# A change to a kernel

A Trainium2 kernel in Tile for eight cores. Each change is traced through the code before it is run; then its result is given, and at the end why.

## The inputs

From the reference program:

~~~python
kernel_name = 'mk_prb_d1_jaxref_r8_5b882e'
~~~

The reference program's inputs, by name, type and shape, before any split over the cores:

~~~text
L0_attn_x: bfloat16 [16, 256, 128]
L0_attn_Wq: bfloat16 [128, 128]
L0_attn_bq: bfloat16 [128]
L0_attn_Wk: bfloat16 [128, 128]
L0_attn_bk: bfloat16 [128]
L0_attn_Wv: bfloat16 [128, 128]
L0_attn_bv: bfloat16 [128]
L0_attn_Wo: bfloat16 [128, 128]
L0_attn_bo: bfloat16 [128]
L0_attn_phase_modulators: bfloat16 [16, 16]
L0_attn_interference_weights: bfloat16 [16]
L0_ffn_gate_w: bfloat16 [8, 128]
L0_ffn_w1: bfloat16 [8, 128, 512]
L0_ffn_b1: bfloat16 [8, 512]
L0_ffn_w2: bfloat16 [8, 512, 128]
L0_ffn_b2: bfloat16 [8, 128]
~~~

## The kernel

This version passes the check below.

~~~python
import itertools
import numpy as np
import concourse.bass as bass
import concourse.tile as tile
from concourse import mybir
from concourse.masks import make_identity
DT = mybir.dt
ALU = mybir.AluOpType
ACT = mybir.ActivationFunctionType
AX = mybir.AxisListType
BF, F32, I32, I16 = DT.bfloat16, DT.float32, DT.int32, DT.int16
ALL = ("core_a", "core_b", "hbm")
NB, SEQ, EMB = 16, 256, 128
NT = NB * SEQ // 128
WL, HD, HPC = 16, 8, 2
NE, DFF, CAP = 8, 512, 640
CB = 8
CT = CB * 2
PIECES = ((0, 0, 2), (0, 2, 8), (1, 0, 8), (0, 8, 16), (1, 8, 14), (1, 14, 16))
SENDS = {3: (0, 8), 4: (8, 14), 5: (14, 16)}
SCALE = 1.0 / float(np.sqrt(HD))
SMAX = 72.0
KERR = 2.7e-18 * 1000000.0
SIDE = {
    (0, 0): "L4 A4 A8 A12", (0, 1): "P0", (0, 2): "Q0", (0, 6): "B4", (0, 7): "X4 B8", (0, 8): "C4 X8", (0, 9): "D4 C8 B12",
    (0, 10): "D8 X12", (0, 11): "C12", (0, 12): "D12",
    (1, 0): "P4 L16", (1, 1): "Q4 P8 M16", (1, 2): "Q8 P12 A16", (1, 3): "Q12 B16 A20", (1, 4): "X16", (1, 5): "C16 B20 A24",
    (1, 6): "D16 X20", (1, 7): "C20 B24 A28", (1, 8): "D20 X24", (1, 9): "C24 B28", (1, 10): "D24 X28", (1, 11): "C28",
    (1, 12): "D28",
    (2, 1): "P16", (2, 2): "Q16 P20", (2, 3): "Q20 P24", (2, 4): "Q24 P28", (2, 5): "Q28",
}
NS = 4
SHIFT = [round(128 * j / NS) for j in range(NS)]
WEIGHT = [round(256 * 2.0 ** (-a / 128)) / 256 for a in SHIFT]
LATE = 2
MOE = (1, 0)
AHEAD = 1000.0
POOL_AHEAD = 3000.0
MARGIN = 2500.0
class Paced:
    def __init__(self, eng, cost):
        self.eng, self.cost, self.t = eng, cost, 0.0
    def __getattr__(self, name):
        call = getattr(self.eng, name)
        def issue(**kw):
            self.t += self.cost(name, kw)
            return call(**kw)
        return issue
def _fast(ap):
    return ap is None or (ap.dtype in (BF, I16) and "PSUM" not in str(ap.space))
def vector_cost(name, kw):
    n = kw["out"].free_size() if "out" in kw else 0
    if name == "bn_stats":
        return 202.0
    if name == "reciprocal":
        return 65.0 + 6.25 * n
    ptr = 60.0 if any(not isinstance(kw.get(z), (int, float, type(None))) for z in ("scalar1", "scalar2", "scalar")) else 0.0
    if name == "tensor_copy":
        return 65.0 + (0.53 if kw["in_"].dtype in (BF, I16) else 1.04) * n
    if name == "tensor_scalar":
        return 65.0 + ptr + (0.294 if _fast(kw["in0"]) else 1.04) * n
    if name == "tensor_tensor":
        return 65.0 + (0.555 if _fast(kw["in0"]) and _fast(kw["in1"]) else 1.04) * n
    return 65.0 + ptr + 1.04 * n
def pool_cost(name, kw):
    n = kw["out"].free_size() if "out" in kw else 64
    if name == "tensor_scalar":
        return (90.0 + 0.93 * n) if n > 200 else 420.0
    if name == "tensor_tensor":
        return 60.0 + 1.95 * n
    return 100.0 + n
def input_shard_spec():
    return {
        "L0_attn_Wq": (None, ALL),
        "L0_attn_Wk": (None, ALL),
        "L0_attn_Wv": (None, ALL),
        "L0_attn_bq": (ALL,),
        "L0_attn_bk": (ALL,),
        "L0_attn_phase_modulators": (None, ALL),
    }
def kernel(tc, ins, outs):
    nc = tc.nc
    ins = {k: v[tuple(slice(None) for _ in v.shape)] for k, v in ins.items()}
    V, G = Paced(nc.vector, vector_cost), Paced(nc.gpsimd, pool_cost)
    S, PE = nc.scalar, nc.tensor
    x = ins["L0_attn_x"]
    out = outs[0][:, :, :]
    groups = [list(range(8))]
    with (
        tc.sbuf_pool(name="const", bufs=1) as cp,
        tc.sbuf_pool(name="work", bufs=2) as wp,
        tc.sbuf_pool(name="epool", bufs=4) as ep,
        tc.sbuf_pool(name="spool", bufs=3) as sp,
        tc.sbuf_pool(name="eoff", bufs=2) as eo,
        tc.sbuf_pool(name="xw", bufs=2) as xw,
        tc.psum_pool(name="ps_s", bufs=2) as ps_s,
        tc.psum_pool(name="ps_pv", bufs=2) as ps_pv,
        tc.psum_pool(name="ps_a", bufs=1) as ps_a,
        tc.psum_pool(name="ps_m", bufs=3) as ps_m,
    ):
        xs = cp.tile([128, NT, EMB], BF, name="xs")
        xv = x.rearrange("b (t p) e -> p (b t) e", p=128)
        wqk = cp.tile([128, 128], BF, name="wqk")
        bqk = cp.tile([128, 1], BF, name="bqk")
        wv = cp.tile([128, HPC * HD], BF, name="wv")
        pm = cp.tile([128, WL, HPC], BF, name="pm")
        iwb = cp.tile([128, WL], BF, name="iwb")
        wst = cp.tile([128, 2, HPC * HD], BF, name="wst")
        xo = cp.tile([128, 4, EMB], BF, name="xo")
        gw = cp.tile([NE, EMB], BF, name="gw")
        b1r = cp.tile([32, 128], BF, name="b1r")
        b2r = cp.tile([NE, EMB], BF, name="b2r")
        bvc = cp.tile([128, 1], BF, name="bvc")
        bor = cp.tile([1, EMB], BF, name="bor")
        wo = cp.tile([128, EMB], BF, name="wo")
        w1s = cp.tile([128, NE, DFF], BF, name="w1s")
        w2s = cp.tile([128, NE, 4, EMB], BF, name="w2s")
        ident = cp.tile([128, 128], BF, name="ident")
        v9 = cp.tile([128, NS, NT, HPC, HD + 1], BF, name="v9")
        hsel = cp.tile([64, HPC], BF, name="hsel")
        cnt = cp.tile([128, NE], F32, name="cnt")
        big = cp.tile([128, 1], F32, name="big")
        flag = cp.tile([1, 1], I32, name="flag")
        nf = WL * HPC
        warm = cp.tile([1, 1], F32, name="warm")
        pmf = cp.tile([128, nf], F32, name="pmf")
        ki = cp.tile([128, nf], I32, name="ki")
        kf = cp.tile([128, nf], F32, name="kf")
        k2 = cp.tile([128, nf], F32, name="k2")
        sn = cp.tile([128, nf], F32, name="sn")
        scl = cp.tile([128, nf], F32, name="scl")
        scb = cp.tile([128, nf], F32, name="scb")
        iw16 = cp.tile([128, WL], F32, name="iw16")
        def rest_of_loads():
            for a, b in ((4, 10), (10, 16), (16, 24), (24, 32)):
                nc.sync.dma_start(out=xs[:, a:b, :], in_=xv[:, a:b, :])
            nc.sync.dma_start(out=gw[:], in_=ins["L0_ffn_gate_w"])
            nc.sync.dma_start(out=b1r[:], in_=ins["L0_ffn_b1"].rearrange("e (j f) -> (e j) f", f=128))
            nc.sync.dma_start(out=b2r[:], in_=ins["L0_ffn_b2"])
            nc.sync.dma_start(out=bvc[:], in_=ins["L0_attn_bv"].unsqueeze(1))
            nc.sync.dma_start(out=bor[:], in_=ins["L0_attn_bo"].unsqueeze(0))
            nc.sync.dma_start(out=wo[:], in_=ins["L0_attn_Wo"])
            nc.sync.dma_start(out=w1s[:], in_=ins["L0_ffn_w1"].rearrange("e d f -> d e f"))
            for e in range(NE):
                nc.sync.dma_start(out=w2s[:, e], in_=ins["L0_ffn_w2"][e].rearrange("(j p) d -> p j d", p=128))
        def constants():
            nc.sync.dma_start(out=xs[:, 0:4, :], in_=xv[:, 0:4, :])
            nc.scalar.dma_start(out=pm[:], in_=ins["L0_attn_phase_modulators"].unsqueeze(0).broadcast_to([128, WL, HPC]))
            for j, nm in enumerate(("L0_attn_Wq", "L0_attn_Wk")):
                nc.sync.dma_start(out=wst[:, j], in_=ins[nm])
            nc.vector.memset(warm[:], 0.0)
            S.activation(out=warm[:], in_=warm[:], func=ACT.Sin)
            nc.vector.memset(bqk[:], 0.0)
            for j, nm in enumerate(("L0_attn_bq", "L0_attn_bk")):
                for h in range(HPC):
                    nc.sync.dma_start(out=bqk[64 * j + 32 * h : 64 * j + 32 * h + HD, :],
                                      in_=ins[nm][h * HD : (h + 1) * HD].unsqueeze(1))
            nc.sync.dma_start(out=wv[:], in_=ins["L0_attn_Wv"])
            nc.sync.dma_start(out=iwb[:], in_=ins["L0_attn_interference_weights"].unsqueeze(0).broadcast_to([128, WL]))
            nc.gpsimd.memset(wqk[:], 0.0)
            make_identity(nc, ident[:])
            G.tensor_copy(out=pmf[:].rearrange("p (h w) -> p w h", h=HPC), in_=pm[:])
            G.tensor_scalar(out=ki[:], in0=pmf[:], scalar1=float(1 / np.pi), scalar2=None, op0=ALU.mult)
            G.tensor_copy(out=kf[:], in_=ki[:])
            for c in (3.140625, float(np.pi - 3.140625)):
                G.tensor_scalar(out=k2[:], in0=kf[:], scalar1=c, scalar2=None, op0=ALU.mult)
                G.tensor_tensor(out=pmf[:], in0=pmf[:], in1=k2[:], op=ALU.subtract)
            S.activation(out=sn[:], in_=pmf[:], func=ACT.Sin)
            S.activation(out=warm[:], in_=warm[:], func=ACT.Exp)
            for j in range(2):
                G.tensor_copy(out=wqk[:, 64 * j : 64 * j + 64].rearrange("p (h c) -> p h c", h=2)[:, :, 0:HD],
                              in_=wst[:, j].rearrange("p (h d) -> p h d", h=HPC))
            G.tensor_tensor(out=sn[:], in0=sn[:], in1=sn[:], op=ALU.mult)
            G.tensor_scalar(out=scl[:], in0=sn[:], scalar1=-SCALE, scalar2=SCALE, op0=ALU.mult, op1=ALU.add)
            G.tensor_scalar(out=scb[:], in0=scl[:], scalar1=float(128.0 / np.log(2.0)), scalar2=None, op0=ALU.mult)
            nc.gpsimd.memset(v9[:, 0], 1.0)
            nc.gpsimd.memset(hsel[:], 0.0)
            for h in range(HPC):
                nc.gpsimd.memset(hsel[32 * h : 32 * h + 32, h : h + 1], 1.0)
            G.tensor_scalar(out=iw16[:], in0=iwb[:], scalar1=1.0 / WL, scalar2=None, op0=ALU.mult)
        def ln_stats(src, n, tag):
            st = wp.tile([128, n, 6], F32, name="st" + tag)
            for t in range(n):
                V.bn_stats(out=st[:, t, :], in_=src[:, t, :])
            yield
            sm = wp.tile([128, n], F32, name="sm" + tag)
            V.tensor_tensor(out=sm[:], in0=st[:, :, 1], in1=st[:, :, 4], op=ALU.add)
            df = wp.tile([128, n], F32, name="df" + tag)
            V.tensor_tensor(out=df[:], in0=st[:, :, 1], in1=st[:, :, 4], op=ALU.subtract)
            vs = wp.tile([128, n], F32, name="vs" + tag)
            V.tensor_tensor(out=vs[:], in0=st[:, :, 2], in1=st[:, :, 5], op=ALU.add)
            V.tensor_tensor(out=df[:], in0=df[:], in1=df[:], op=ALU.mult)
            V.scalar_tensor_tensor(out=vs[:], in0=df[:], scalar=32.0, in1=vs[:], op0=ALU.mult, op1=ALU.add)
            V.tensor_scalar(out=vs[:], in0=vs[:], scalar1=1.0 / 128, scalar2=1e-5, op0=ALU.mult, op1=ALU.add)
            yi = wp.tile([128, n], I32, name="yi" + tag)
            V.tensor_scalar(out=yi[:], in0=vs[:].bitcast(I32), scalar1=1, scalar2=None, op0=ALU.arith_shift_right)
            V.tensor_scalar(out=yi[:], in0=yi[:], scalar1=-1.0, scalar2=float(0x5F3759DF), op0=ALU.mult, op1=ALU.add)
            rs = wp.tile([128, n], F32, name="rs" + tag)
            y = yi[:].bitcast(F32)
            for it in range(3):
                t = wp.tile([128, n], F32, name="nt" + tag)
                V.scalar_tensor_tensor(out=t[:], in0=y, scalar=-0.5, in1=y, op0=ALU.mult, op1=ALU.mult)
                V.tensor_tensor(out=t[:], in0=t[:], in1=vs[:], op=ALU.mult)
                V.scalar_tensor_tensor(out=rs[:], in0=t[:], scalar=1.5, in1=y, op0=ALU.add, op1=ALU.mult)
                y = rs[:]
            nm = wp.tile([128, n], F32, name="nm" + tag)
            V.scalar_tensor_tensor(out=nm[:], in0=sm[:], scalar=-0.5, in1=rs[:], op0=ALU.mult, op1=ALU.mult)
            yield sm, rs, nm
        traced = set()
        qT = cp.tile([64, NT * 128], BF, name="qT")
        kT = cp.tile([64, NT * 128], BF, name="kT")
        ssb = {}
        traced = set()
        st = {}
        def scores(g, h):
            st["ps", g] = []
            for b in (g // 2, g // 2 + 1):
                ps = ps_s.tile([128, 2, SEQ], F32, name="ps")
                for kt in range(2):
                    PE.matmul(ps[:, kt], lhsT=kT[32 * h : 32 * h + HD, (2 * b + kt) * 128 : (2 * b + kt + 1) * 128],
                              rhs=qT[32 * h : 32 * h + HD, b * SEQ : (b + 1) * SEQ], start=True, stop=True)
                st["ps", g].append(ps)
        def scores_out(g, h, first=False):
            for b, ps in zip((g // 2, g // 2 + 1), st["ps", g]):
                key = (h, b // CB)
                if key not in ssb:
                    ssb[key] = sp.tile([128, CB, 2, SEQ], F32, name="s")
                if first:
                    V.tensor_copy(out=ssb[key][:, b % CB, 0], in_=ps[:, 0])
                    S.copy(out=ssb[key][:, b % CB, 1], in_=ps[:, 1])
                else:
                    V.tensor_copy(out=ssb[key][:, b % CB], in_=ps[:])
                traced.add((h, b))
        def stage(kind, g, first=False):
            if kind == "L":
                n = {0: 4, 4: 12, 16: 16}[g]
                it = ln_stats(xs[:, g : g + n, :], n, f"_{g}")
                st["ln"] = it if g == 16 else list(it)[-1]
                st["g0"] = g
                if g == 16:
                    next(it)
            elif kind == "M":
                st["ln"] = list(st["ln"])[-1]
            elif kind == "A":
                _, rs, nm = st["ln"]
                xn = st["xn", g] = wp.tile([128, 4, EMB], BF, name="xn")
                for t in range(4):
                    i = g - st["g0"] + t
                    if first and t % 2:
                        S.activation(out=xn[:, t, :], in_=xs[:, g + t, :], func=ACT.Identity, scale=rs[:, i : i + 1],
                                     bias=nm[:, i : i + 1])
                    else:
                        (V if first else G).tensor_scalar(out=xn[:, t, :], in0=xs[:, g + t, :], scalar1=rs[:, i : i + 1],
                                                          scalar2=nm[:, i : i + 1], op0=ALU.mult, op1=ALU.add)
            elif kind == "B":
                pt = st["pt", g] = ps_m.tile([128, 512], BF, name="mm")
                for t in range(4):
                    PE.transpose(pt[:, 128 * t : 128 * t + 128], st["xn", g][:, t, :], ident[:])
            elif kind == "X":
                xnT = st["xnT", g] = wp.tile([128, 512], BF, name="xnT")
                V.tensor_copy(out=xnT[:], in_=st["pt", g][:])
                pq = st["pq", g] = ps_m.tile([128, 512], F32, name="mm")
                PE.matmul(pq[:], lhsT=wqk[:], rhs=xnT[:], start=True, stop=True)
            elif kind == "C":
                pq = st["pq", g]
                for o in ((0, 256), (256, 512)) if first else ((0, 512),):
                    cols = slice(g * 128 + o[0], g * 128 + o[1])
                    V.tensor_scalar(out=qT[:, cols], in0=pq[0:64, o[0] : o[1]], scalar1=bqk[0:64, :], scalar2=None, op0=ALU.add)
                    if first:
                        S.activation(out=kT[:, cols], in_=pq[64:128, o[0] : o[1]], func=ACT.Identity, bias=bqk[64:128, :])
                    else:
                        V.tensor_scalar(out=kT[:, cols], in0=pq[64:128, :], scalar1=bqk[64:128, :], scalar2=None, op0=ALU.add)
                scores(g, 0)
                pvv = st["pvv", g] = ps_m.tile([128, 4, HPC, HD], F32, name="mm")
                for t in range(4):
                    PE.matmul(pvv[:, t], lhsT=st["xnT", g][:, t * 128 : (t + 1) * 128], rhs=wv[:], start=True, stop=True)
            elif kind == "D":
                scores_out(g, 0, first)
                V.tensor_copy(out=v9[:, 0, g : g + 4, :, 0:HD], in_=st["pvv", g][:])
                if g % 16 == 12:
                    for j in range(1, NS):
                        G.tensor_scalar(out=v9[:, j, g - 12 : g + 4], in0=v9[:, 0, g - 12 : g + 4], scalar1=WEIGHT[j],
                                        scalar2=0.0, op0=ALU.mult, op1=ALU.add)
            elif kind == "P":
                scores(g, 1)
            elif kind == "Q":
                scores_out(g, 1)
        nrm = cp.tile([128, NT, 2, HPC], F32, name="nrm")
        def norms(g):
            cols = slice(g * 128, g * 128 + 512)
            sq = cp.tile([64, 2, 512], BF, name="sq")
            V.tensor_tensor(out=sq[:, 0], in0=qT[:, cols], in1=qT[:, cols], op=ALU.mult)
            V.tensor_tensor(out=sq[:, 1], in0=kT[:, cols], in1=kT[:, cols], op=ALU.mult)
            yield
            pn = ps_m.tile([128, 4, 2, HPC], F32, name="mm")
            for t in range(4):
                for j in range(2):
                    PE.matmul(pn[:, t, j], lhsT=sq[:, j, 128 * t : 128 * t + 128], rhs=hsel[:], start=True, stop=True)
            yield
            V.tensor_copy(out=nrm[:, g : g + 4], in_=pn[:])
        def check_range():
            nb16 = cp.tile([128, NT * 2 * HPC], BF, name="nb16")
            V.tensor_scalar(out=nb16[:], in0=nrm[:].rearrange("p t j h -> p (t j h)"), scalar1=1.01, scalar2=None, op0=ALU.mult)
            yield
            pn = ps_m.tile([128, 128], BF, name="mm")
            PE.transpose(pn[:], nb16[:], ident[:])
            yield
            nmx = cp.tile([128, 1], BF, name="nmx")
            V.tensor_reduce(out=nmx[:], in_=pn[:], axis=AX.X, op=ALU.max)
            yield
            pr1 = ps_m.tile([1, 128], BF, name="mm")
            PE.transpose(pr1[:], nmx[:], ident[:])
            yield
            bm = cp.tile([1, NB, 2, HPC], F32, name="bm")
            pv4 = pr1[:].rearrange("p (b t j) -> p b t j", b=NB, t=2)
            row = cp.tile([1, NB, 2, 2 * HPC], F32, name="nrow")
            V.tensor_copy(out=row[:], in_=pv4)
            V.tensor_tensor(out=bm[:].rearrange("p b j h -> p b (j h)"), in0=row[:, :, 0], in1=row[:, :, 1], op=ALU.max)
            bp = cp.tile([1, NB, HPC], F32, name="bp")
            V.tensor_tensor(out=bp[:], in0=bm[:, :, 0], in1=bm[:, :, 1], op=ALU.mult)
            ok = cp.tile([1, NB, HPC], F32, name="okr")
            V.tensor_scalar(out=ok[:], in0=bp[:], scalar1=(SMAX / SCALE) ** 2, scalar2=None, op0=ALU.is_le)
            okm = cp.tile([1, 1], F32, name="okm")
            V.tensor_reduce(out=okm[:], in_=ok[:].rearrange("p b h -> p (b h)"), axis=AX.X, op=ALU.min)
            nc.vector.memset(big[:], 0.0)
            V.tensor_scalar(out=big[0:1, :], in0=okm[:], scalar1=-1.0, scalar2=1.0, op0=ALU.mult, op1=ALU.add)
        base = cp.tile([128, 4, EMB], BF, name="base")
        base_all = cp.tile([128, 8, 4, EMB], BF, name="base_all")
        def moe():
            onesb = cp.tile([128, 128], BF, name="onesb")
            nc.gpsimd.memset(onesb[:], 1.0)
            tri = cp.tile([128, 128], BF, name="tri")
            nc.gpsimd.memset(tri[:], 1.0)
            nc.gpsimd.affine_select(out=tri[:], in_=tri[:], compare_op=ALU.is_ge, fill=0.0, base=0,
                            pattern=[[1, 128]], channel_multiplier=-1)
            lt = cp.tile([128, 8, 8], F32, name="lt")
            nc.gpsimd.memset(lt[:], 1.0)
            nc.gpsimd.affine_select(out=lt[:], in_=lt[:], compare_op=ALU.is_gt, fill=0.0, base=0,
                            pattern=[[1, 8], [-1, 8]], channel_multiplier=0)
            sel = cp.tile([128, 8], F32, name="sel")
            G.tensor_copy(out=sel[:].unsqueeze(1), in_=lt[:, bass.ds(pid, 1), :])
            ewt = cp.tile([128, NE], F32, name="ewt")
            nc.gpsimd.iota(ewt[:], pattern=[[-1, NE]], base=NE, channel_multiplier=0, allow_small_or_imprecise_dtypes=True)
            siw = cp.tile([128, 1], F32, name="siw")
            V.tensor_reduce(out=siw[:], in_=iw16[:], axis=AX.X, op=ALU.add)
            sm, rs, nm = list(ln_stats(xo[:], 4, "_o"))[-1]
            xno = wp.tile([128, 4, EMB], BF, name="xn")
            for t in range(4):
                G.tensor_scalar(out=xno[:, t, :], in0=xo[:, t, :], scalar1=rs[:, t : t + 1],
                                scalar2=nm[:, t : t + 1], op0=ALU.mult, op1=ALU.add)
            yield
            pg = ps_m.tile([128, 512], BF, name="mm")
            PE.transpose(pg[:, 0:NE], gw[:], ident[0:NE, 0:NE])
            PE.transpose(pg[:, 128:160], b1r[:], ident[0:32, 0:32])
            gT = cp.tile([128, NE], BF, name="gT")
            V.tensor_copy(out=gT[:], in_=pg[:, 0:NE])
            b1s = cp.tile([128, 32], F32, name="b1s")
            V.tensor_copy(out=b1s[:], in_=pg[:, 128:160])
            pt = ps_m.tile([128, 512], BF, name="mm")
            for t in range(4):
                PE.transpose(pt[:, 128 * t : 128 * t + 128], xo[:, t, :], ident[:])
            xoT = wp.tile([128, 512], BF, name="xnT")
            V.tensor_copy(out=xoT[:], in_=pt[:])
            pt2 = ps_m.tile([128, 512], BF, name="mm")
            for t in range(4):
                PE.transpose(pt2[:, 128 * t : 128 * t + 128], xno[:, t, :], ident[:])
            xnoT = wp.tile([128, 512], BF, name="xnT")
            V.tensor_copy(out=xnoT[:], in_=pt2[:])
            yield
            pl = ps_m.tile([128, 5, NE], F32, name="mm")
            for t in range(4):
                PE.matmul(pl[:, t], lhsT=xoT[:, 128 * t : 128 * t + 128], rhs=gT[:], start=True, stop=True)
            PE.matmul(pl[:, 4], lhsT=onesb[:], rhs=gT[:], start=True, stop=True)
            gs = cp.tile([128, NE], F32, name="gs")
            V.tensor_scalar(out=gs[:], in0=pl[:, 4], scalar1=-0.5, scalar2=None, op0=ALU.mult)
            lgt = cp.tile([128, 4, NE], F32, name="lgt")
            for t in range(4):
                V.scalar_tensor_tensor(out=lgt[:, t], in0=gs[:], scalar=sm[:, t : t + 1], in1=pl[:, t], op0=ALU.mult, op1=ALU.add)
            V.tensor_tensor(out=lgt[:], in0=lgt[:], in1=rs[:].unsqueeze(2).broadcast_to([128, 4, NE]), op=ALU.mult)
            mx = cp.tile([128, 4], F32, name="mx")
            V.tensor_reduce(out=mx[:], in_=lgt[:], axis=AX.X, op=ALU.max)
            V.tensor_tensor(out=lgt[:], in0=lgt[:], in1=mx[:].unsqueeze(2).broadcast_to([128, 4, NE]), op=ALU.subtract)
            mk = cp.tile([128, 4, NE], F32, name="mk")
            V.scalar_tensor_tensor(out=mk[:], in0=lgt[:], scalar=0.0, in1=ewt[:].unsqueeze(1).broadcast_to([128, 4, NE]),
                                   op0=ALU.is_equal, op1=ALU.mult)
            fm = cp.tile([128, 4], F32, name="fm")
            V.tensor_reduce(out=fm[:], in_=mk[:], axis=AX.X, op=ALU.max)
            mkb = cp.tile([128, 4, NE], BF, name="mkb")
            V.tensor_tensor(out=mkb[:], in0=mk[:], in1=fm[:].unsqueeze(2).broadcast_to([128, 4, NE]), op=ALU.is_equal)
            for _ in range(3):
                yield
            ex = cp.tile([128, 4, NE], F32, name="ex")
            S.activation(out=ex[:], in_=lgt[:], func=ACT.Exp)
            zz = cp.tile([128, 4], F32, name="zz")
            V.tensor_reduce(out=zz[:], in_=ex[:], axis=AX.X, op=ALU.add)
            pr = cp.tile([128, 4], F32, name="pr")
            V.reciprocal(out=pr[:], in_=zz[:])
            yield
            pc = ps_m.tile([128, 5, NE], F32, name="mm")
            for t in range(4):
                PE.matmul(pc[:, 4], lhsT=onesb[:], rhs=mkb[:, t], start=(t == 0), stop=(t == 3))
            for t in range(4):
                for t2 in range(t + 1):
                    PE.matmul(pc[:, t], lhsT=(tri if t2 == t else onesb)[:], rhs=mkb[:, t2], start=(t2 == 0), stop=(t2 == t))
            V.tensor_copy(out=cnt[:], in_=pc[:, 4])
            rk = cp.tile([128, 4, NE], F32, name="rk")
            V.tensor_copy(out=rk[:], in_=pc[:, 0:4])
            cnt_all = cp.tile([128, 8, NE], F32, name="cnt_all")
            with tc.collective(replica_groups=groups, shared_outs=[cnt_all[:]], sems=1) as cc:
                inc = cc.remote_dma_broadcast_einops(cnt_all[:], cnt[:], remote_sem=cc.sems[0], repeat="R p f -> S p R f")
                cc.wait_inc(cc.sems[0], inc, acquire=[cnt_all[:]])
            yield
            off = cp.tile([128, 8, NE], F32, name="off")
            for _ in range(3):
                yield
            V.tensor_tensor(out=off[:], in0=cnt_all[:], in1=sel[:].unsqueeze(2).broadcast_to([128, 8, NE]), op=ALU.mult)
            offs = cp.tile([128, NE], F32, name="offs")
            V.tensor_reduce(out=offs[:], in_=off[:].rearrange("p r e -> p e r"), axis=AX.X, op=ALU.add)
            V.tensor_tensor(out=rk[:], in0=rk[:], in1=offs[:].unsqueeze(1).broadcast_to([128, 4, NE]), op=ALU.add)
            gate = cp.tile([128, 4, NE], F32, name="gate")
            V.scalar_tensor_tensor(out=gate[:], in0=rk[:], scalar=CAP + 0.5, in1=mkb[:], op0=ALU.is_lt, op1=ALU.mult)
            V.tensor_tensor(out=gate[:], in0=gate[:], in1=pr[:].unsqueeze(2).broadcast_to([128, 4, NE]), op=ALU.mult)
            gateb = cp.tile([128, 4, NE], BF, name="gateb")
            V.tensor_copy(out=gateb[:], in_=gate[:])
            pgt = ps_m.tile([NE, 512], BF, name="mm")
            for t in range(4):
                PE.transpose(pgt[:, 128 * t : 128 * t + 128], gateb[:, t], ident[:])
            bvr = cp.tile([128, 128], BF, name="bvr")
            V.tensor_scalar(out=bvr[:], in0=onesb[:], scalar1=bvc[:], scalar2=None, op0=ALU.mult)
            pb = ps_m.tile([128, 2, EMB], F32, name="mm")
            PE.matmul(pb[:, 0], lhsT=bvr[:], rhs=wo[:], start=True, stop=True)
            PE.matmul(pb[:, 1], lhsT=onesb[0:1, :], rhs=bor[:], start=True, stop=True)
            crow = cp.tile([128, EMB], F32, name="crow")
            V.tensor_scalar(out=crow[:], in0=pb[:, 0], scalar1=siw[:], scalar2=None, op0=ALU.mult)
            V.tensor_tensor(out=crow[:], in0=crow[:], in1=pb[:, 1], op=ALU.add)
            gateT = cp.tile([NE, 512], BF, name="gateT")
            V.tensor_copy(out=gateT[:], in_=pgt[:])
            yield
            pb2 = ps_m.tile([128, 4, EMB], F32, name="mm")
            for t in range(4):
                PE.matmul(pb2[:, t], lhsT=gateT[:, 128 * t : 128 * t + 128], rhs=b2r[:], start=True, stop=True)
            acc = cp.tile([128, 4, EMB], F32, name="macc")
            G.tensor_tensor(out=acc[:], in0=xo[:], in1=crow[:].unsqueeze(1).broadcast_to([128, 4, EMB]), op=ALU.add)
            yield
            V.tensor_tensor(out=acc[:], in0=pb2[:], in1=acc[:], op=ALU.add)
            st["experts"] = True
            for e in range(NE):
                hts = []
                def hidden(j):
                    ph = ps_m.tile([128, 512], F32, name="mm")
                    PE.matmul(ph[:], lhsT=w1s[:, e, 128 * j : 128 * j + 128], rhs=xnoT[:], start=True, stop=True)
                    return j, ph
                def relu(j, ph):
                    ht = cp.tile([128, 512], BF, name=f"ht{j}")
                    V.tensor_scalar(out=ht[:], in0=ph[:], scalar1=b1s[:, 4 * e + j : 4 * e + j + 1], scalar2=0.0,
                                    op0=ALU.add, op1=ALU.max)
                    hts.append(ht)
                two = [hidden(0), hidden(1)]
                yield True
                for z in two:
                    relu(*z)
                two = [hidden(2), hidden(3)]
                yield True
                for z in two:
                    relu(*z)
                py = ps_m.tile([128, 4, EMB], F32, name="mm")
                for t in range(4):
                    for j in range(4):
                        PE.matmul(py[:, t], lhsT=hts[j][:, 128 * t : 128 * t + 128], rhs=w2s[:, e, j], start=(j == 0),
                                  stop=(j == 3))
                yield True
                ge = cp.tile([128, 4, EMB], F32, name="ge")
                V.tensor_tensor(out=ge[:], in0=py[:], in1=gate[:, :, e : e + 1].broadcast_to([128, 4, EMB]), op=ALU.mult)
                G.tensor_tensor(out=(base if e == NE - 1 else acc)[:], in0=ge[:], in1=acc[:], op=ALU.add)
            yield
            with tc.collective(replica_groups=groups, shared_outs=[base_all[:]], sems=1) as cc:
                inc = cc.remote_dma_broadcast_einops(base_all[:], base[:], remote_sem=cc.sems[0], repeat="R p t f -> S p R t f")
                cc.wait_inc(cc.sems[0], inc, acquire=[base_all[:]])
            st["moe"] = act + 9000.0
            yield
        def guard():
            steps = [norms(g) for g in range(0, NT, 4)]
            for i in range(len(steps) + 2):
                for z in steps[max(0, i - 2) : i + 1]:
                    next(z, None)
                yield
            for _ in check_range():
                yield
            every = cp.tile([128, 8], F32, name="every")
            with tc.collective(replica_groups=groups, shared_outs=[every[:]], sems=1) as cc:
                inc = cc.remote_dma_broadcast_einops(every[:].unsqueeze(2), big[:], remote_sem=cc.sems[0], repeat="R p f -> S p R f")
                cc.wait_inc(cc.sems[0], inc, acquire=[every[:]])
            for _ in range(4):
                yield
            V.tensor_reduce(out=flag[:], in_=every[0:1, :], axis=AX.X, op=ALU.max)
        comb = cp.tile([128, NT, HPC, HD], BF, name="comb")
        ov = out.rearrange("b (t p) e -> p (b t) e", p=128)
        bav = base_all[:].rearrange("p r t e -> p (r t) e")
        def finish(b0, b1):
            n = 2 * (b1 - b0)
            cTA = cp.tile([128, 2, CT * 128], BF, name="xs")
            cT, cA = cTA[0:16, 0, 0 : n * 128], cTA[:, 1, 0 : n * 128]
            pts = []
            for g in range(0, n + 4, 4):
                if g < n:
                    pt = ps_m.tile([16, 512], BF, name="mm")
                    for t in range(4):
                        PE.transpose(pt[:, 128 * t : 128 * t + 128], comb[:, 2 * b0 + g + t].rearrange("p h d -> p (h d)"), ident[:])
                    pts.append((g, pt))
                if g:
                    g2, pt = pts.pop(0)
                    V.tensor_copy(out=cT[:, g2 * 128 : (g2 + 4) * 128], in_=pt[:])
                    yield
            with tc.collective(replica_groups=groups, shared_outs=[cA], sems=1) as cc:
                inc = cc.remote_dma_broadcast_einops(cA, cT, remote_sem=cc.sems[0], repeat="R p f -> S (R p) f")
                cc.wait_inc(cc.sems[0], inc, acquire=[cA])
            for _ in range(5):
                yield
            while not st.get("moe") or (act < st["moe"] and cur < len(PIECES)):
                yield
            pos = []
            for g in range(0, n + 4, 4):
                if g < n:
                    po = ps_m.tile([128, 4, EMB], F32, name="mm")
                    for t in range(4):
                        PE.matmul(po[:, t], lhsT=cA[:, (g + t) * 128 : (g + t + 1) * 128], rhs=wo[:], start=True, stop=True)
                    pos.append((g, po))
                if g:
                    g2, po = pos.pop(0)
                    ot = wp.tile([128, 4, EMB], BF, name="xn")
                    V.tensor_tensor(out=ot[:], in0=po[:], in1=bav[:, 2 * b0 + g2 : 2 * b0 + g2 + 4, :], op=ALU.add)
                    nc.sync.dma_start(out=ov[:, 2 * b0 + g2 : 2 * b0 + g2 + 4, :], in_=ot[:])
                    yield
        ET = mybir.EngineType
        with tc.manual_schedule(engines={ET.DVE, ET.Pool, ET.Activation, ET.PE, ET.SP}):
            constants()
            stage("L", 0)
            rest_of_loads()
            for kind in "ABXCD":
                stage(kind, 0, True)
            pid = nc.gpsimd.partition_id()
            nc.gpsimd.dma_start(out=xo[:], in_=x[bass.ds(pid * 2, 2), :, :].rearrange("b (t p) e -> p (b t) e", p=128))
        tc.no_sync_barrier()
        order = tc.manual_schedule(engines={ET.PE})
        mit, git, fit = moe(), guard(), iter(())
        unit = [187.0 + 0.833 * (b1 - b0) * 2 * SEQ for _, b0, b1 in PIECES]
        lo, hi = [0] * len(PIECES), [WL] * len(PIECES)
        made, prepared = [], []
        held = 0
        cur, act = 0, 0.0
        def choose():
            t = max(V.t, G.t, act)
            for i in range(max(cur, 1), min(cur + 2, len(PIECES))):
                h, b0, b1 = PIECES[i]
                nw = CB // (b1 - b0)
                if not all((h, b) in traced for b in range(b0, b1)) or hi[i] - lo[i] < 2 or nw > 1:
                    continue
                need = 2.0 * nw * (b1 - b0) * 2 * SEQ + MARGIN
                if i > cur or t + need < act + (hi[i] - lo[i] - 1 - nw) * unit[i]:
                    return i, nw
            return None
        def begin():
            nonlocal held
            pick = choose() if held < 2 else None
            if pick is None:
                return False
            i, nw = pick
            h, b0, b1 = PIECES[i]
            nb = b1 - b0
            hi[i] -= nw
            held += 1
            E = eo.tile([128, CB, 2, SEQ], BF, name="Eo")
            for z in range(nw):
                col = h * WL + hi[i] + z
                G.tensor_scalar(out=E[:, z * nb : (z + 1) * nb].bitcast(I16), in0=ssb[(h, b0 // CB)][:, b0 % CB : b0 % CB + nb],
                                scalar1=scb[:, col : col + 1], scalar2=127.0 * 128.0, op0=ALU.mult, op1=ALU.add)
            made.append((i, list(range(hi[i], hi[i] + nw)), E, nw * nb // 2, G.t))
            return True
        def prepare(until):
            if not made or prepared or made[0][-1] + 1500.0 > until:
                return False
            i, ws, E, hb, t = made.pop(0)
            V.t = max(V.t, t)
            halves = []
            for c in (0, hb):
                n = E[:, c : c + hb]
                forms = [n]
                for j in range(1, NS):
                    e = xw.tile([128, CB // 2, 2, SEQ], BF, name=f"e{j}")[:, 0:hb]
                    eng = G if j == NS - 1 and G.t < V.t - 500.0 else V
                    eng.tensor_scalar(out=e.bitcast(I16), in0=n.bitcast(I16), scalar1=1.0, scalar2=float(SHIFT[j]),
                                      op0=ALU.mult, op1=ALU.add)
                    forms.append(e)
                halves.append(forms)
            prepared.append((i, ws, halves, hb, max(V.t, eng.t)))
            return True
        def accumulate(accp, p, gn, n2, k0):
            for z in range(gn):
                PE.matmul(accp, lhsT=ident[:], rhs=p[:, z * n2 : (z + 1) * n2].rearrange("p t d -> p (t d)"),
                          start=(k0 + z == 0), stop=(k0 + z == WL - 1))
        def piece_done(i, accp):
            nonlocal fit
            h, b0, b1 = PIECES[i]
            V.tensor_copy(out=comb[:, 2 * b0 : 2 * b1, h, :], in_=accp.rearrange("p (t d) -> p t d", d=HD))
            if i in SENDS:
                fit = itertools.chain(fit, finish(*SENDS[i]))
        norms_due, sums, pv, npv, nslot, pet = [], [], None, 0, 0, 0.0
        V.t = G.t = 0.0
        for cur, (h, b0, b1) in enumerate(PIECES):
            if cur == 1:
                order.__enter__()
            nb = b1 - b0
            n2 = 2 * nb
            gsz = min(8, 512 // (n2 * 9))
            accp = ps_a.tile([128, CT * HD], F32, name="accp")[:, 0 : n2 * HD]
            s_ap = ssb[(h, b0 // CB)][:, b0 % CB : b0 % CB + nb]
            group = []
            def slot(k, w, forms):
                nonlocal pv, npv, nslot, pet
                nslot += 1
                for z in SIDE.get((cur, k), "").split():
                    stage(z[0], int(z[1:]))
                pet += (850.0 if len(forms(0)) == 1 else 3350.0) * nb / CB + 350.0
                pet += 450.0 * len(SIDE.get((cur, k), "").split())
                if (cur, k) >= MOE and (nslot % 3 or "experts" not in st):
                    if next(mit, None):
                        pet += 1200.0
                if (cur, k) >= (2, 7) and nslot % 2 == 0:
                    next(git, None)
                next(fit, None)
                j = k % gsz
                gn = min(gsz, WL - (k - j))
                if j == 0:
                    while sum(z[1] is not None for z in norms_due) >= 2:
                        normalise()
                    npv += 1
                    if cur >= 3 and npv % 2:
                        pv = ps_s.tile([128, gn * n2, HD + 1], F32, name="ps")
                    else:
                        pv = ps_pv.tile([128, gn * n2, HD + 1], F32, name="pv")
                    group.clear()
                group.append(w)
                for b in range(nb):
                    es = forms(b)
                    for qt in range(2):
                        for f, e in enumerate(es):
                            for kt in range(2):
                                PE.matmul(pv[:, j * n2 + 2 * b + qt], lhsT=e[:, kt, 128 * qt : 128 * qt + 128],
                                          rhs=v9[:, f, 2 * (b0 + b) + kt, h, :], start=(f == 0 and kt == 0),
                                          stop=(f == len(es) - 1 and kt == 1))
                while sums and sums[0][0] <= nslot and sums[0][1] <= act:
                    _, _, fn, *args = sums.pop(0)
                    fn(*args)
                if j == gn - 1:
                    norms_due.append((act + 50.0 * n2 + 200.0, pv, gn, n2, accp, list(group), k - j))
                    if k == WL - 1:
                        norms_due.append((act, None, cur, accp))
            def normalise():
                _, pv, *args = norms_due.pop(0)
                if pv is None:
                    sums.append((nslot + LATE, V.t + 1500.0, piece_done, *args))
                    return
                gn, n2, accp, ws, k0 = args
                r = wp.tile([128, 56], F32, name="r")[:, 0 : gn * n2]
                V.reciprocal(out=r, in_=pv[:, :, HD])
                if gn > 1 and ws == list(range(ws[0], ws[0] + gn)):
                    V.tensor_tensor(out=r.rearrange("p (w t) -> p w t", w=gn), in0=r.rearrange("p (w t) -> p w t", w=gn),
                                    in1=iw16[:, ws[0] : ws[0] + gn].unsqueeze(2).broadcast_to([128, gn, n2]), op=ALU.mult)
                else:
                    for z, w in enumerate(ws):
                        V.tensor_scalar(out=r[:, z * n2 : (z + 1) * n2], in0=r[:, z * n2 : (z + 1) * n2],
                                        scalar1=iw16[:, w : w + 1], scalar2=None, op0=ALU.mult)
                p = wp.tile([128, 56, HD], BF, name=f"p{k0 // 3 % 2}")[:, 0 : gn * n2]
                V.tensor_tensor(out=p, in0=pv[:, :, 0:HD], in1=r.unsqueeze(2).broadcast_to([128, gn * n2, HD]), op=ALU.mult)
                sums.append((nslot + LATE, V.t + 1500.0, accumulate, accp, p, gn, n2, k0))
            def pace(until):
                while True:
                    if norms_due and norms_due[0][0] <= V.t:
                        normalise()
                    elif V.t >= until:
                        break
                    elif not prepare(until):
                        if norms_due and norms_due[0][0] <= until:
                            V.t = norms_due[0][0]
                        else:
                            break
                while G.t < act + POOL_AHEAD and begin():
                    pass
            k = 0
            while k < WL:
                if lo[cur] < hi[cur]:
                    w = lo[cur]
                    lo[cur] += 1
                    if nb > CB // 2 or w % (CB // nb) == 0:
                        whole = ep.tile([128, CB, 2, SEQ], BF, name="E")
                    E = whole[:, 0:nb] if nb > CB // 2 else whole[:, w * nb % CB : w * nb % CB + nb]
                    S.activation(out=E, in_=s_ap, func=ACT.Exp, scale=scl[:, h * WL + w : h * WL + w + 1])
                    V.t, G.t, pet = max(V.t, act), max(G.t, act), max(pet, act)
                    act += unit[cur]
                    slot(k, w, lambda b: [E[:, b]])
                    k += 1
                    pace(act + AHEAD)
                elif not prepared:
                    assert prepare(1e12)
                while prepared and prepared[0][0] == cur and (prepared[0][-1] + MARGIN < act and pet < act or lo[cur] == hi[cur]):
                    _, ws, halves, hb, _ = prepared[0]
                    z = len(ws) - 1
                    slot(k, ws.pop(), lambda b: [e[:, (z * nb + b) % hb] for e in halves[(z * nb + b) // hb]])
                    k += 1
                    if not ws:
                        prepared.pop(0)
                        held -= 1
                        pace(act + AHEAD)
                    if nb < CB // 2:
                        break
        cur = len(PIECES)
        while norms_due or sums:
            if norms_due:
                normalise()
            while sums:
                _, _, fn, *args = sums.pop(0)
                fn(*args)
        for _ in itertools.chain(mit, git, fit):
            pass
        order.__exit__(None, None, None)
        fv = nc.values_load(flag[0:1, 0:1], min_val=0, max_val=1)
        with tc.If(fv != 0):
            with tc.For_i(0, NB, 1) as b:
                zs = cp.tile([128, HPC, 2, SEQ], F32, name="w2s")
                zqk = cp.tile([HD, HPC, 2, SEQ], BF, name="w1s")
                sb, ac = {}, {}
                for h in range(HPC):
                    zq, zk = zqk[:, h, 0], zqk[:, h, 1]
                    V.tensor_copy(out=zq, in_=qT[32 * h : 32 * h + HD, bass.ds(b * SEQ, SEQ)])
                    V.tensor_copy(out=zk, in_=kT[32 * h : 32 * h + HD, bass.ds(b * SEQ, SEQ)])
                    for qt in range(2):
                        ps = ps_s.tile([128, 2, SEQ], F32, name="ps")
                        PE.matmul(ps[:, 0], lhsT=zq[:, 128 * qt : 128 * qt + 128], rhs=zk, start=True, stop=True)
                        sb[h, qt] = zs[:, h, qt]
                        V.tensor_copy(out=sb[h, qt], in_=ps[:, 0])
                        ac[h, qt] = cp.tile([128, HD], F32, name=f"za{h}{qt}")
                        nc.vector.memset(ac[h, qt][:], 0.0)
                with tc.For_i(0, WL, 1) as w:
                    for h in range(HPC):
                        for qt in range(2):
                            def zt(name, dt=F32, n=SEQ):
                                return (cp if name[0] in "gh" else wp).tile([128, n], dt, name=name)
                            t, u, kq = zt("ge"), zt("ht0"), zt("ht1", I32)
                            V.tensor_scalar(out=t[:], in0=sb[h, qt], scalar1=scl[:, bass.ds(w + h * WL, 1)], scalar2=None, op0=ALU.mult)
                            V.tensor_tensor(out=u[:], in0=t[:], in1=t[:], op=ALU.mult)
                            V.tensor_scalar(out=u[:], in0=u[:], scalar1=KERR, scalar2=None, op0=ALU.mult)
                            V.tensor_scalar(out=kq[:], in0=u[:], scalar1=float(0.5 / np.pi), scalar2=None, op0=ALU.mult)
                            kf2 = zt("ht2")
                            V.tensor_copy(out=kf2[:], in_=kq[:])
                            for c in (6.28125, float(2 * np.pi - 6.28125)):
                                V.scalar_tensor_tensor(out=u[:], in0=kf2[:], scalar=-c, in1=u[:], op0=ALU.mult, op1=ALU.add)
                            S.activation(out=u[:], in_=u[:], func=ACT.Sin, scale=0.5)
                            V.tensor_tensor(out=u[:], in0=u[:], in1=u[:], op=ALU.mult)
                            V.tensor_scalar(out=u[:], in0=u[:], scalar1=-2.0, scalar2=1.0, op0=ALU.mult, op1=ALU.add)
                            V.tensor_tensor(out=t[:], in0=t[:], in1=u[:], op=ALU.mult)
                            mxw = zt("r", F32, 1)
                            V.tensor_reduce(out=mxw[:], in_=t[:], axis=AX.X, op=ALU.max)
                            V.tensor_scalar(out=mxw[:], in0=mxw[:], scalar1=-1.0, scalar2=None, op0=ALU.mult)
                            e = zt("ht3", BF)
                            S.activation(out=e[:], in_=t[:], func=ACT.Exp, bias=mxw[:])
                            pe2 = ps_m.tile([128, 2, 128], BF, name="mm")
                            for kt in range(2):
                                PE.transpose(pe2[:, kt], e[:, 128 * kt : 128 * kt + 128], ident[:])
                            eT = wp.tile([128, 2, 128], BF, name="p0")
                            V.tensor_copy(out=eT[:], in_=pe2[:])
                            pvz = ps_pv.tile([128, HD + 1], F32, name="pv")
                            for kt in range(2):
                                PE.matmul(pvz[:], lhsT=eT[:, kt], rhs=v9[:, 0, bass.ds(b * 2 + kt, 1), h, :], start=(kt == 0), stop=(kt == 1))
                            rz = zt("r", F32, 1)
                            V.reciprocal(out=rz[:], in_=pvz[:, HD : HD + 1])
                            V.tensor_tensor(out=rz[:], in0=rz[:], in1=iw16[:, bass.ds(w, 1)], op=ALU.mult)
                            V.scalar_tensor_tensor(out=ac[h, qt][:], in0=pvz[:, 0:HD], scalar=rz[:], in1=ac[h, qt][:],
                                                   op0=ALU.mult, op1=ALU.add)
                for h in range(HPC):
                    for qt in range(2):
                        V.tensor_copy(out=comb[:, bass.ds(b * 2 + qt, 1), h, :], in_=ac[h, qt][:].unsqueeze(1))
            for z in ((0, 8), (8, 16)):
                for _ in finish(*z):
                    pass
~~~

## The check

Each version is built for the chip and then run in the instruction-level simulator with its race detector on. The run must end, and the outputs must be finite and agree with the reference within bounds. A version can fail by a data race, a semaphore race, a deadlock, NaN or inf, wrong values, a read of memory that it has not written, or a refusal by the build. The simulator fills memory that was never written with NaN and refuses most reads of bytes that still belong to an earlier tile. Tile gives a tile its slot at its first write; tiles of one tag take their slots in the order in which the code first writes them, while other ready work may be reordered; a deadlock over slots is found when the kernel is built. The race detector takes semaphore waits and drains, with what follows from them, as order. Queue order serves between TensorE's matmuls and transposes, except in the row-tile case below; on another engine it does not order a compute instruction's write after an earlier compute instruction's read, whatever the distance. It also counts as data races, when nothing orders them, two engines on one PSUM bank and 32-partition quadrant, reads included; two matmuls from different row tiles of one tiling mode into one bank and quadrant; and two Pool instructions in which different Q7 cores both read or both write the same 16 partitions, the cores being counted from each operand's start partition. A wait on an engine's compute instruction covers its earlier compute instructions. Most reads of SBUF or PSUM bytes last written under another tensor's name are refused, padding included.

## Change 1, to the kernel above

~~~diff
--- before.py
+++ after.py
@@ -16,24 +16,23 @@
 NE, DFF, CAP = 8, 512, 640
 CB = 8
 CT = CB * 2
-PIECES = ((0, 0, 2), (0, 2, 8), (1, 0, 8), (0, 8, 16), (1, 8, 14), (1, 14, 16))
-SENDS = {3: (0, 8), 4: (8, 14), 5: (14, 16)}
+PIECES = ((0, 0, 2), (1, 0, 2), (0, 2, 8), (1, 2, 8), (0, 8, 16), (1, 8, 14), (1, 14, 16))
+SENDS = {4: (0, 8), 5: (8, 14), 6: (14, 16)}
 SCALE = 1.0 / float(np.sqrt(HD))
 SMAX = 72.0
 KERR = 2.7e-18 * 1000000.0
 SIDE = {
-    (0, 0): "L4 A4 A8 A12", (0, 1): "P0", (0, 2): "Q0", (0, 6): "B4", (0, 7): "X4 B8", (0, 8): "C4 X8", (0, 9): "D4 C8 B12",
-    (0, 10): "D8 X12", (0, 11): "C12", (0, 12): "D12",
-    (1, 0): "P4 L16", (1, 1): "Q4 P8 M16", (1, 2): "Q8 P12 A16", (1, 3): "Q12 B16 A20", (1, 4): "X16", (1, 5): "C16 B20 A24",
-    (1, 6): "D16 X20", (1, 7): "C20 B24 A28", (1, 8): "D20 X24", (1, 9): "C24 B28", (1, 10): "D24 X28", (1, 11): "C28",
-    (1, 12): "D28",
-    (2, 1): "P16", (2, 2): "Q16 P20", (2, 3): "Q20 P24", (2, 4): "Q24 P28", (2, 5): "Q28",
+    (0, 0): "L4 A4 A8 A12", (0, 1): "P0", (0, 2): "Q0", (0, 6): "B4", (0, 8): "X4 B8", (0, 10): "C4 X8", (0, 12): "D4 C8 B12",
+    (0, 14): "D8 X12", (1, 0): "C12", (1, 2): "D12", (1, 6): "P4", (1, 8): "Q4 P8 L16", (1, 12): "Q8 P12",
+    (2, 0): "Q12 M16", (2, 3): "A16", (2, 4): "B16 A20", (2, 5): "X16", (2, 6): "C16 B20 A24", (2, 7): "D16 X20",
+    (2, 8): "C20 B24 A28", (2, 9): "D20 X24", (2, 10): "C24 B28", (2, 11): "D24 X28", (2, 12): "C28", (2, 13): "D28",
+    (3, 1): "P16", (3, 2): "Q16 P20", (3, 3): "Q20 P24", (3, 4): "Q24 P28", (3, 5): "Q28",
 }
 NS = 4
 SHIFT = [round(128 * j / NS) for j in range(NS)]
 WEIGHT = [round(256 * 2.0 ** (-a / 128)) / 256 for a in SHIFT]
 LATE = 2
-MOE = (1, 0)
+MOE = (2, 0)
 AHEAD = 1000.0
 POOL_AHEAD = 3000.0
 MARGIN = 2500.0
@@ -550,7 +549,7 @@
         cur, act = 0, 0.0
         def choose():
             t = max(V.t, G.t, act)
-            for i in range(max(cur, 1), min(cur + 2, len(PIECES))):
+            for i in range(cur, min(cur + 2, len(PIECES))):
                 h, b0, b1 = PIECES[i]
                 nw = CB // (b1 - b0)
                 if not all((h, b) in traced for b in range(b0, b1)) or hi[i] - lo[i] < 2 or nw > 1:
@@ -607,7 +606,7 @@
         norms_due, sums, pv, npv, nslot, pet = [], [], None, 0, 0, 0.0
         V.t = G.t = 0.0
         for cur, (h, b0, b1) in enumerate(PIECES):
-            if cur == 1:
+            if cur == 2:
                 order.__enter__()
             nb = b1 - b0
             n2 = 2 * nb
@@ -625,7 +624,7 @@
                 if (cur, k) >= MOE and (nslot % 3 or "experts" not in st):
                     if next(mit, None):
                         pet += 1200.0
-                if (cur, k) >= (2, 7) and nslot % 2 == 0:
+                if (cur, k) >= (3, 7) and nslot % 2 == 0:
                     next(git, None)
                 next(fit, None)
                 j = k % gsz
@@ -634,7 +633,7 @@
                     while sum(z[1] is not None for z in norms_due) >= 2:
                         normalise()
                     npv += 1
-                    if cur >= 3 and npv % 2:
+                    if cur >= 4 and npv % 2:
                         pv = ps_s.tile([128, gn * n2, HD + 1], F32, name="ps")
                     else:
                         pv = ps_pv.tile([128, gn * n2, HD + 1], F32, name="pv")
~~~

### Trace

1. The hunks in order.
   - `PIECES` goes from six entries to seven. The first six head-1 batches split into `(1, 0, 2)` and `(1, 2, 8)`, and `SENDS` keys become 4, 5, 6. This touches `ssb`, `accp`, `pv`, `comb`.
   - `SIDE` is respaced, touching tags `ps`, `mm`, `xn`, `xnT`, `s`.
   - `MOE` moves to (2, 0).
   - `choose` starts at `cur` instead of `max(cur, 1)`.
   - `order.__enter__()` moves to `cur == 2`, so TensorE is unpinned through pieces 0 and 1.
   - The guard starts at (3, 7), and `ps_s` serves as pv from `cur >= 4`.

2. Coverage and first reads of scores. Piece 1 evaluates `ssb[(1, 0)]` at its start; Q0 at (0,2) created it and wrote batches 0 and 1. Piece 2 needs head 0, batches 2..7: D4 (0,12), D8 (0,14), D12 (1,2). Piece 3 needs Q4 (1,8), Q8 (1,12), Q12 (2,0). Piece 4 needs D16, D20, D24, D28, the last at (2,13). Pieces 5 and 6 need Q16..Q28, ending (3,5). Each k from 0 to 15 reaches `slot` once, so no SIDE entry is skipped. All are written before use.

3. Tag `s` has 3 buffers and four keys: (0,0), (1,0), (0,1) at D16 and (1,1) at Q16 in (3,2). The fourth takes the buffer of (0,0), last read by piece 2, including its Pool offload. Piece 2 is traced whole before (3,2), so this closes.

4. `v9`. Piece 1 reads form 0, batches 0..1, head 1, written by D0 for both heads. The weighted forms for batches 0..7 come from D12 at (1,2). `choose` can pick piece 2 only after all its batches are in `traced`, which D12 completes, and the forms are read in piece 2. Batches 8..15 get theirs at (2,13), before piece 4.

5. Does `range(cur, ...)` let piece 0 or 1 be offloaded? For width 2, `nw = 8 // 2 = 4`, and `nw > 1` continues. For widths 6 and 8, `nw` is 1. Could a piece cur+1 item get ahead of a cur item and stall the `prepared` loop? `t` never falls, while `act + (hi - lo - 1 - nw) * unit` is constant over ScalarE slots and drops when `hi` drops. A refusal of cur is therefore permanent, and the list stays in piece order. `held < 2` still bounds `Eo`.

6. Tag `ps`, 2 buffers, two tiles per `scores`. The sequence is C0 D0 P0 Q0 C4 D4 C8 D8 C12 D12 P4 Q4 P8 Q8 P12 Q12 C16 D16 ... P28 Q28. At (0,12) D4 precedes C8; at (1,8) Q4 precedes P8. Every pair is read before the next is written. Heads 0 and 1 use row tiles 0 and 32, but a buffer changes head only behind VectorE/ScalarE reads that Tile waits on. pv enters `ps_s` only after Q28.

7. Tags `xn` and `xnT`, 2 buffers each. A4, A8 and A12 precede B4 in the code, but Pool and TensorE are unpinned there, and B4 depends only on A4. B12 is at (0,12). The MoE's `xno` comes at (2,0) and is transposed at (2,1). A16 is at (2,3), A20 follows B16, A24 follows B20, A28 follows B24. For `xnT`, `xnoT` holds one buffer through the experts, so X20 must follow C16: X16 (2,5), C16 (2,6), X20 (2,7), C20 (2,8), X24, C24, X28, C28. One buffer is enough.

8. Tag `mm`, 3 buffers. In pieces 0 and 1 the live count stays at two or below: after (0,8) pq4 and pt8, after (0,10) pvv4 and pq8. The MoE takes one step per slot through (2,14), so (2,k) runs step k+1 for k up to 14. Step 7 at (2,6) adds `pc` to pvv16 and pt20: three. Step 11 falls at (2,10), after "C24 B28": pvv24 and pt28 are live, then `pgt` and `pb` are written before either is read. That is four tiles for three buffers. Before the change step 11 met "D24 X28", leaving only pq28, so this is a new squeeze.

9. Does that squeeze deadlock? TensorE is pinned there: pgt transposes, then the `pb` matmul, which needs a buffer. The reader of pgt is `V.tensor_copy(out=gateT[:], in_=pgt[:])`; it depends on the transposes alone. `order` pins only `ET.PE`, so VectorE may run that copy ahead of the `crow` operations waiting on `pb`. The copy of pvv24 in D24 and the pt28 copy in X28 are likewise ready from earlier TensorE work. Three buffers can be released without anything behind `pb`. No cycle; it costs only time.

10. Step 13 at (2,12): C28 leaves pvv28. `pb2` is read before `hidden(0)` and `hidden(1)`, so three are live. D28 frees pvv28 at (2,13). From (3,7) the guard holds one `pn` across yields beside two hidden tiles: three, and the relus depend on nothing later on TensorE.

11. TensorE unpinned in piece 1: can two pv accumulation groups in one bank interleave, so that a second `start` clears the first's bits? The Trainium skill states that a flagged first matmul clears the whole bank's bits over its quadrants. With one form, each group is kt 0 then kt 1, both reading the same E slice and a `v9` block already written in D0. Neither becomes ready ahead of the other, and two TensorE instructions on one bank of one tile keep the code's order in the queue under Tile, so each group stays whole. `accp` holds a single group whose writes overlap, which orders them. It has one buffer, and `piece_done` is queued before the next piece's first `accumulate`.

12. Tag p0: `k0 // 3 % 2` is 0 for k0 = 0 and 8, so pieces 0 and 1 write four p0 tiles through two buffers. The third needs the first's accumulate, queued about a piece earlier. By the kernel's own V.t and act estimates, piece 1's first accumulate lands near (1,11). Its buffer is wanted again only after (2,3). Piece 1's second lands near (2,1) and its buffer is wanted around (2,12).

13. Layer-norm state: L16 at (1,8) sets `g0` to 16 and no A stage uses the old value afterwards. M16 at (2,0) finishes the generator before A16.

14. Sends: `(0, 8)` follows piece 4, with pieces 0..3 filling both heads. `(8, 14)` follows pieces 4 and 5, `(14, 16)` pieces 4 and 6. The xs-tag reuse in `finish` follows A28. `npv` is 2+2+4+4 = 12 at piece 4, as before at piece 3.

15. No write is missing and no new operand form appears. The riskiest new access is the fourth `mm` tile at (2,10), closed by the unpinned `gateT` copy that frees pgt. A smaller risk is the free TensorE order in piece 1, closed by the code's order that matmuls into one bank of one tile keep. The forecast is a pass, with a slot deadlock the leading alternative.

Verdict before the run: it passes the check (chance of passing: 77 in 100).

### Result

The version passed the check.

## Why change 1 passed

A near version deadlocked:

~~~text
concourse.bass_interp.DeadlockException: Deadlock detected!
Tile sq_2374 (needed by I-2375, InstTensorTensor from kernel.py::46) is waiting for a slot of tag 'sq' (without tag= or offset=, a tile's tag is its name) of pool 'const' (bufs=1); all of that tag's slots are held by sq_2294.
Tile xnT_1090 (needed by I-1091, InstTensorCopy from kernel.py::46) is waiting for a slot of tag 'xnT' (without tag= or offset=, a tile's tag is its name) of pool 'work' (bufs=2); all of that tag's slots are held by xnT_972, xnT_979.
[cut]
~~~

From that version to this one:

~~~diff
--- before.py
+++ after.py
@@ -25,6 +25,6 @@
     (0, 0): "L4 A4 A8 A12", (0, 1): "P0", (0, 2): "Q0", (0, 6): "B4", (0, 8): "X4 B8", (0, 10): "C4 X8", (0, 12): "D4 C8 B12",
     (0, 14): "D8 X12", (1, 0): "C12", (1, 2): "D12", (1, 6): "P4", (1, 8): "Q4 P8 L16", (1, 12): "Q8 P12",
-    (2, 0): "Q12 M16 A16", (2, 1): "B16 A20", (2, 2): "X16", (2, 3): "C16 B20 A24", (2, 4): "D16 X20", (2, 5): "C20 B24 A28",
-    (2, 6): "D20 X24", (2, 7): "C24 B28", (2, 8): "D24 X28", (2, 9): "C28", (2, 10): "D28",
+    (2, 0): "Q12 M16", (2, 3): "A16", (2, 4): "B16 A20", (2, 5): "X16", (2, 6): "C16 B20 A24", (2, 7): "D16 X20",
+    (2, 8): "C20 B24 A28", (2, 9): "D20 X24", (2, 10): "C24 B28", (2, 11): "D24 X28", (2, 12): "C28", (2, 13): "D28",
     (3, 1): "P16", (3, 2): "Q16 P20", (3, 3): "Q20 P24", (3, 4): "Q24 P28", (3, 5): "Q28",
 }
~~~

The xnT tag of pool `work` has two buffers, and the MoE fills both in its second step, at (2,1): `xoT` and `xnoT`. `xnoT` is kept until the last `hidden` matmul. `xoT` is freed by the `pl` matmuls of the third step, at (2,2). From `if cur == 2: order.__enter__()` TensorE runs in code order, and `slot` traces SIDE stages before `next(mit, None)`.

The near version had `(2, 2): "X16"`. X16's copy into xnT then needs `xoT`'s buffer. `xoT`'s readers, the `pl` matmuls, stand behind X16's `pq` matmul, which needs that copy: a cycle. The message prints xnT_1090, needed by an InstTensorCopy, with xnT_972 and xnT_979 holding the slots. The message gives no stage names, but its numbers fit X16's tile, `xoT` and `xnoT`. Tiles and instructions appear to share one count, since xnT_1090 stands beside I-1091. After `xoT` the code has its copy, the `pt2` tile and four transposes, so `xnoT` comes seven later, as 979 does after 972. No other two xnT tiles are so close, and X16's is the next one written in the code. The sq line is likely downstream: `sq` is freed by `norms` matmuls later on the stuck queue.

The passing row puts X16 at (2,5), three slots after the `pl` matmuls. `xoT` is already free by TensorE order. After that the stages share one buffer: C16 precedes X20, C20 precedes X24, C24 precedes X28.

The deciding rule comes from the message and the stated slot rule: one tag's tiles are first written in code order, and a cycle of slot waits is refused at build. The pinned order is in the code.

On a chip. No chip run of this version is shown, and a pass in the simulator leaves that open.

The trace in hindsight. The forecast was right, but the decisive risk was only partly closed. Step 7 handles the right tag and correctly orders X20 after C16. It counts only `xnoT` and never mentions `xoT`, the second holder until (2,2), so it does not show why X16 at (2,5) is late enough. Step 15 then ranks the `mm` squeeze at (2,10) as riskiest; the near version stuck on xnT.

Step 1 is false: "The first six head-1 batches split"; the two new pieces cover eight, 2 plus 6.

The recount of MoE steps holds: step 3 at (2,2), step 11 at (2,10). The build settles the doubts in steps 8 and 9. Step 12 leans on estimated V.t times; the pass settles them for this build only.

To carry over. When side stages are respaced against a generator sharing their two-buffer tag on a pinned TensorE, list every tile the generator holds and check that each short-lived one's last matmul is traced before the stage that needs its buffer.
